# A change to a kernel

A Trainium2 kernel in raw Bass. Each change is traced through the code before it is run; then its result is given, and at the end why.

## The inputs

The reference program's inputs, by name, type and shape:

~~~text
L0_attn_x: float32 [4, 512, 128]
L0_attn_Wq: float32 [128, 128]
L0_attn_bq: float32 [128]
L0_attn_Wk: float32 [128, 128]
L0_attn_bk: float32 [128]
L0_attn_Wv: float32 [128, 128]
L0_attn_bv: float32 [128]
L0_attn_Wl: float32 [128, 128]
L0_attn_bl: float32 [128]
L0_attn_Wo: float32 [128, 128]
L0_attn_bo: float32 [128]
L0_ffn_W_r: float32 [128, 128]
L0_ffn_W_k: float32 [128, 128]
L0_ffn_W_v: float32 [128, 128]
L0_ffn_mu_r: float32 [128]
L0_ffn_mu_k: float32 [128]
~~~

## The kernel

This version passes the check below. Parts that the changes do not touch are left out, as marked.

~~~python
import concourse.bass as bass
from concourse import mybir
from contextlib import ExitStack
def sandwich_kernel(nc, x, Wq, bq, Wk, bk, Wv, bv, Wl, bl, Wo, bo, W_r, W_k, W_v, mu_r, mu_k, out):
    fp32 = mybir.dt.float32
    bf16 = mybir.dt.bfloat16
    u32 = mybir.dt.uint32
    ALU = mybir.AluOpType
    ACT = mybir.ActivationFunctionType
    AX = mybir.AxisListType
    ds = bass.ds
    NB, T, E = x.shape
    H = 16
    D = E // H
    P = 128
    NT = T // P
    GH = 4
    NG = H // GH
    BLK = NG * NT
    LEAD = 6
    PARTS = 3
    ROWS = PARTS * PARTS * D
    KMAX = 96
    KEXP = KMAX + PARTS
    QUAD = 32
    SCALE = float(D) ** -0.5
    EPS = 1e-5
    MINUS_ONES = 0xBF80BF80
    ctx = ExitStack()
    with ctx:
        def sb(name, shape, dt=fp32):
            return ctx.enter_context(nc.sbuf_tensor(name, shape, dt))
        def pb(name, shape, dt=fp32):
            return ctx.enter_context(nc.psum_tensor(name, shape, dt))
        def sem(name):
            return ctx.enter_context(nc.semaphore(name))
        CYC = 2 * PARTS - 1
        q_scr = nc.dram_tensor("q_scr", [NB, CYC, D, H, T], bf16, kind="Internal").ap()
        k_scr = nc.dram_tensor("k_scr", [NB, PARTS, D, H, T], bf16, kind="Internal").ap()
        ident = sb("ident", [P, P])
        ident_b = sb("ident_b", [P, P], bf16)
        w_in = sb("w_in", [P, 9, E])
        WQ, WK, WV, WL, WO, WR, WKF, WVF = range(8)
        w_T = sb("w_T", [P, 5, E])
        T_WK, T_WV, T_WR, T_WKF, T_WVF = range(5)
        w_kl = sb("w_kl", [P, 2, E])
        vec = sb("vec", [P, 8])
        V_BQ, V_BK, V_BV, V_BL, V_MR, V_MK = range(6)
# ... lines 49 to 52 left out
        bout = sb("bout", [P, NT, E])
        neghalf = sb("neghalf", [P, NT])
        eps = sb("eps", [P, NT])
        one = sb("one", [P, 1])
        minus = sb("minus", [P, NT])
        idle = sb("idle", [P, 1])
        x_all = sb("x_all", [P, NB, NT * E])
# ... lines 60 to 68 left out
        kf = sb("kf", [P, T])
# ... lines 70 to 72 left out
        QS = [sb(f"QS{g}", [P, GH, T], bf16) for g in range(NG)]
        KS = [sb(f"KS{g}", [P, GH, T], bf16) for g in range(NG)]
# ... lines 75 to 77 left out
        MC = GH * NT
# ... lines 79 to 81 left out
        o_sb = sb("o_sb", [P, T])
        rsum = sb("rsum", [P, NT, GH])
        oq = sb("oq", [P, NT, H, D])
        oT = sb("oT", [P, T])
        ysb = sb("ysb", [P, NT, E])
        st_y = sb("st_y", [P, NT, 6])
        mv_y = sb("mv_y", [P, NT, 2])
        ve_y = sb("ve_y", [P, NT])
        rs_y = sb("rs_y", [P, NT])
        nm_y = sb("nm_y", [P, NT])
        nb_y = sb("nb_y", [P, NT])
        zy = sb("zy", [P, NT, E])
        x1 = sb("x1", [P, NT, E])
        st_1 = sb("st_1", [P, NT, 6])
        mv_1 = sb("mv_1", [P, NT, 2])
        ve_1 = sb("ve_1", [P, NT])
        rs_1 = sb("rs_1", [P, NT])
        nm_1 = sb("nm_1", [P, NT])
        nb_1 = sb("nb_1", [P, NT])
        x1h = sb("x1h", [P, NT, E])
        xs = sb("xs", [P, 1 + T])
        dx = sb("dx", [P, T])
        xr = sb("xr", [P, T])
        xk = sb("xk", [P, T])
        krelu = sb("krelu", [P, T])
        kact = sb("kact", [P, T])
        er = sb("er", [P, NT * E])
        rr = sb("rr", [P, NT * E])
        f_sb = sb("f_sb", [P, NT, E])
        st_f = sb("st_f", [P, NT, 6])
        mv_f = sb("mv_f", [P, NT, 2])
        ve_f = sb("ve_f", [P, NT])
        rs_f = sb("rs_f", [P, NT])
        nm_f = sb("nm_f", [P, NT])
        nb_f = sb("nb_f", [P, NT])
        zf = sb("zf", [P, NT, E])
        out_sb = sb("out_sb", [P, NT, E])
        psA = pb("psA", [P, 2, 2, T])
        psB = pb("psB", [P, 2, T])
        psO = pb("psO", [P, T])
        psM = pb("psM", [P, T])
# ... lines 123 to 158 left out
        WW = CYC + PARTS
        ld = [sem(f"ld{g}") for g in range(NG)]
        LW = PARTS + 1
# ... lines 162 to 173 left out
        pv_done = sem("pv_done")
        o_tak = sem("o_tak")
        on_rdy = sem("on_rdy")
        o_rec = sem("o_rec")
        on_tak = sem("on_tak")
# ... lines 179 to 181 left out
        y_tak = sem("y_tak")
        y_st = sem("y_st")
        y_ve = sem("y_ve")
        y_rs = sem("y_rs")
        y_nm = sem("y_nm")
        y_nb = sem("y_nb")
        y_z = sem("y_z")
        x1_rdy = sem("x1_rdy")
        x1_st = sem("x1_st")
        x1_ve = sem("x1_ve")
        x1_rs = sem("x1_rs")
        x1_nm = sem("x1_nm")
        x1_nb = sem("x1_nb")
        x1_h = sem("x1_h")
        x1T_rdy = sem("x1T_rdy")
        x1T_tak = sem("x1T_tak")
        d_rdy = sem("d_rdy")
        xk_rdy = sem("xk_rdy")
        xr_rdy = sem("xr_rdy")
        kf_rdy = sem("kf_rdy")
        kf_tak = sem("kf_tak")
        ka_rdy = sem("ka_rdy")
        r_rdy = sem("r_rdy")
        r_tak = sem("r_tak")
        r_add = sem("r_add")
        r_rec = sem("r_rec")
        f_rdy = sem("f_rdy")
        f_tak = sem("f_tak")
        f_st = sem("f_st")
        f_ve = sem("f_ve")
        f_rs = sem("f_rs")
        f_nm = sem("f_nm")
        f_nb = sem("f_nb")
        f_z = sem("f_z")
        out_rdy = sem("out_rdy")
        out_wr = sem("out_wr")
        JOBS = [("F", "on-1", on_tak, NG, 0), ("M", "m1", m_tak, NG, 2), ("F", "oT", oT_tak, 1, 0),
                ("F", "y", y_tak, 1, 0), ("N", "on0", on_tak, NG, 1), ("M", "m2", m_tak, NG, 3),
                ("F", "x1T", x1T_tak, 1, 0), ("N", "on1", on_tak, NG, 2), ("M", "m3", m_tak, NG, 4),
                ("F", "kf", kf_tak, 1, 0), ("F", "r", r_tak, 1, 0), ("F", "f", f_tak, 1, 0),
                ("N", "on2", on_tak, NG, 3), ("L", "m4", m_tak, NG, 5)]
        def job_before(b, job, first, last):
            have = [j for j in JOBS if not (first and j[0] == "F") and not (last and j[0] == "L")]
            at = [j[1] for j in have].index(job)
            if not at:
                return m_tak, b * NG + 1
            _, _, taken, a, c = have[at - 1]
            return taken, b * a + c
        def later(n):
            return not isinstance(n, int) or n > 0
        TAIL = BLK - LEAD
        def score_bank(n, i, last):
            if last and n >= TAIL and i >= 2:
                return psA[:, 0, i - 2, :]
            return psB[:, i % 2, :]
        block = ctx.enter_context(nc.Block())
        @block.sync
        def _(sp):
            def load_x(b):
                sp.dma_start(x_all[:, b, :].rearrange("p (t c) -> p t c", t=NT),
                             x[b, :, :].rearrange("(t p) c -> p t c", p=P)).then_inc(s_xin[b], 16)
            load_x(0)
            for i, w in ((WQ, Wq), (WK, Wk), (WV, Wv), (WL, Wl)):
                sp.dma_start(w_in[:, i, :], w[:, :]).then_inc(s_w[i], 16)
            for i, v in ((V_BQ, bq), (V_BK, bk), (V_BV, bv), (V_BL, bl), (V_MR, mu_r), (V_MK, mu_k)):
                sp.dma_start(vec[:, i:i + 1], v.rearrange("(p a) -> p a", a=1)).then_inc(s_vec, 16)
            sp.dma_start(bo_row[:, :], bo.rearrange("(a n) -> a n", a=1)).then_inc(s_vec, 16)
            def write_parts(b):
                for scr, parts, slots, first, second, third in ((q_scr, qp, CYC, q_tak, q_p1, q_p2),
                                                                (k_scr, kp, PARTS, k_tak, k_p1, k_p2)):
                    for i, (made, count) in enumerate(((first, 2 * b + 2), (second, b + 1), (third, b + 1))):
                        sp.wait_ge(made, count)
                        for slot in range(i, slots, PARTS):
                            sp.dma_start(scr[b, slot, :, :, :].rearrange("d h n -> h d n"),
                                         parts[:, b % 2, i, :]).then_inc(qk_wr[b], 16)
            def load_group(b, g):
# ... lines 258 to 264 left out
                sp.dma_start(KS[g][0:ROWS, :, :].rearrange("p h n -> p (h n)"),
                             k_src.rearrange("a i d h n -> a (i d) (h n)")
                             .broadcast_to([PARTS, PARTS * D, GH * T])).then_inc(ld[g], 16)
            def put_maxima(n, g):
                sp.wait_ge(m_tak, n + 1)
                sp.dma_start(QS[g][KMAX:KEXP, :, :].rearrange("p h n -> p (h n)"),
                             mmT[:, :]).then_inc(m_in, 16)
            def store(b):
                sp.wait_ge(out_rdy, b + 1)
                sp.dma_start(out[ds(b, 1), :, :].rearrange("a (t p) c -> (a p) t c", p=P),
                             out_sb[:, :, :]).then_inc(out_wr, 16)
            for b in range(1, NB):
                load_x(b)
            write_parts(0)
            sp.wait_ge(qk_wr[0], 16 * WW)
            for g in range(NG):
                sp.wait_ge(s_padp, (1, 2, 5, 8)[g])
                if g < 2:
                    sp.wait_ge(s_padv, 2 * g + 2)
                load_group(0, g)
            write_parts(1)
            write_parts(2)
            put_maxima(0, 0)
            write_parts(3)
            for b in range(1, NB):
                sp.wait_ge(qk_wr[b], 16 * WW)
            def batch(b, first, last):
                for g in range(NG):
                    if g < NG - 1 or not last:
                        put_maxima(b * NG + (g + 1), (g + 1) % NG)
                    if not last:
                        sp.wait_ge(b_rdy, b * (BLK * GH) + GH * NT * (g + 1))
                        load_group(b + 1, g)
                if not first:
                    store(b - 1)
            batch(0, True, False)
            with sp.Fori(1, NB - 1) as i:
                batch(i, False, False)
            batch(NB - 1, False, True)
            store(NB - 1)
            sp.wait_ge(out_wr, 16 * NB)
        @block.gpsimd
        def _(pool):
            steps = [0]
            def link(ins):
                steps[0] += 1
                ins.then_inc(s_const, 1)
                pool.wait_ge(s_const, steps[0])
            link(nc.gpsimd.memset(ident[:, :], 0.0))
            link(nc.gpsimd.affine_select(out=ident[:, :], in_=ident[:, :], compare_op=ALU.not_equal,
                                         fill=1.0, base=0, pattern=[[-1, P]], channel_multiplier=1))
            nc.gpsimd.tensor_copy(ident_b[:, :], ident[:, :]).then_inc(s_ident, 1)
            for dst, value in ((neghalf, -0.5), (eps, EPS), (one, 1.0), (minus, -1.0)):
                last = nc.gpsimd.memset(dst[:, :], value)
            link(last)
            def copy(dst, src, free):
                return nc.gpsimd.tensor_tensor(dst, src, one[:, :].broadcast_to([P, free]), ALU.mult)
            def rstd_x(b):
                pool.wait_ge(x_st, (b + 1) * (2 * NT))
                nc.gpsimd.tensor_tensor(ve_x[:, b, :], mv_x[:, b, :, 1], eps[:, :],
                                        ALU.add).then_inc(x_ve, 1)
                pool.wait_ge(x_ve, b + 1)
                nc.gpsimd.tensor_tensor(rs_x[:, b, :], ve_x[:, b, :], neghalf[:, :],
                                        ALU.pow).then_inc(x_rs, 1)
            def scale_and_shift(b, stats, mv, ve, rs, nm, nb, v_sem, r_sem, m_sem, b_sem):
                pool.wait_ge(stats, (b + 1) * (2 * NT))
                nc.gpsimd.tensor_tensor(ve[:, :], mv[:, :, 1], eps[:, :], ALU.add).then_inc(v_sem, 1)
                nc.gpsimd.tensor_tensor(nm[:, :], mv[:, :, 0], minus[:, :], ALU.mult).then_inc(m_sem, 1)
                pool.wait_ge(v_sem, b + 1)
                nc.gpsimd.tensor_tensor(rs[:, :], ve[:, :], neghalf[:, :], ALU.pow).then_inc(r_sem, 1)
                pool.wait_ge(m_sem, b + 1)
                pool.wait_ge(r_sem, b + 1)
                nc.gpsimd.tensor_tensor(nb[:, :], nm[:, :], rs[:, :], ALU.mult).then_inc(b_sem, 1)
            def split_qk(b):
                for full, rest, parts, taken, r1, p2 in ((qf, qr, qp, q_tak, q_r1, q_p2),
                                                         (kf, kr, kp, k_tak, k_r1, k_p2)):
                    pool.wait_ge(taken, b * 2 + 2)
                    pool.wait_ge(p2, b)
                    nc.gpsimd.tensor_tensor(rest[:, :], full[:, :], parts[:, b % 2, 0, :],
                                            ALU.subtract).then_inc(r1, 1)
                for rest, parts, p1, p2 in ((qr, qp, q_p1, q_p2), (kr, kp, k_p1, k_p2)):
                    pool.wait_ge(p1, b + 1)
                    nc.gpsimd.tensor_tensor(parts[:, b % 2, 2, :], rest[:, :], parts[:, b % 2, 1, :],
                                            ALU.subtract).then_inc(p2, 1)
            def v_group(b, g, first):
                if not first:
                    pool.wait_ge(pv_done, b * BLK + (NT * (g + 1) - BLK))
                v = v_st[:, ds(b, 1), :].rearrange("p a (t h d) -> p (a t) h d", t=NT, h=H)
                nc.gpsimd.tensor_tensor(Vg[:, g, :, :, 0:D], v[:, :, GH * g:GH * (g + 1), :],
                                        one[:, :].unsqueeze(2).unsqueeze(3).broadcast_to([P, NT, GH, D]),
                                        ALU.mult).then_inc(vg_rdy, 1)
            pads = [0]
            def pad(ap, value):
                pads[0] += 1
                nc.gpsimd.memset(ap.rearrange("p h n -> p (h n)").bitcast(u32), value)\
                    .then_inc(s_padp, 1)
                pool.wait_ge(s_padp, pads[0])
            def split_maxima(n, g):
                pool.wait_ge(a_max, (n + 1) * (2 * NT))
                if later(n):
                    pool.wait_ge(m_rdy, n)
# ... lines 366 to 387 left out
            split_qk(1)
            pool.wait_ge(v_tak, 1)
            for g in range(NG):
                v_group(0, g, True)
# ... lines 392 to 394 left out
            def batch(b, first, last):
                if not first:
                    v_group(b, NG - 1, False)
                split_maxima(b * NG + 1, 1)
                if not first:
                    scale_and_shift(b - 1, y_st, mv_y, ve_y, rs_y, nm_y, nb_y, y_ve, y_rs, y_nm, y_nb)
                split_maxima(b * NG + 2, 2)
                if not first:
                    add_x(b - 1)
                if not last:
                    v_group(b + 1, 0, False)
                if not first:
                    scale_and_shift(b - 1, x1_st, mv_1, ve_1, rs_1, nm_1, nb_1, x1_ve, x1_rs, x1_nm,
                                    x1_nb)
                    subtract_previous(b - 1)
                if not last:
                    v_group(b + 1, 1, False)
                split_maxima(b * NG + 3, 3)
                if not first:
                    square(b - 1)
                if not last:
                    v_group(b + 1, 2, False)
                    split_maxima(b * NG + 4, 0)
                if not first:
                    finish(b - 1)
            def add_x(e):
                pool.wait_ge(y_z, e + 1)
                nc.gpsimd.tensor_tensor(x1[:, :, :].rearrange("p t c -> p (t c)"),
                                        x_all[:, ds(e, 1), :].rearrange("p a n -> p (a n)"),
                                        zy[:, :, :].rearrange("p t c -> p (t c)"),
                                        ALU.add).then_inc(x1_rdy, 1)
            def subtract_previous(e):
                pool.wait_ge(x1T_tak, e + 1)
                nc.gpsimd.tensor_tensor(dx[:, :], xs[:, 1:1 + T], xs[:, 0:T],
                                        ALU.subtract).then_inc(d_rdy, 1)
            def square(e):
                pool.wait_ge(kf_tak, e + 1)
                nc.gpsimd.tensor_tensor(kact[:, :], krelu[:, :], krelu[:, :],
                                        ALU.mult).then_inc(ka_rdy, 1)
            def finish(e):
                scale_and_shift(e, f_st, mv_f, ve_f, rs_f, nm_f, nb_f, f_ve, f_rs, f_nm, f_nb)
                pool.wait_ge(f_z, e + 1)
                if later(e):
                    pool.wait_ge(out_wr, e * 16)
                nc.gpsimd.tensor_tensor(out_sb[:, :, :], x1[:, :, :], zf[:, :, :],
                                        ALU.add).then_inc(out_rdy, 1)
            batch(0, True, False)
            with pool.Fori(1, NB - 1) as i:
                batch(i, False, False)
            batch(NB - 1, False, True)
            e = NB - 1
            scale_and_shift(e, y_st, mv_y, ve_y, rs_y, nm_y, nb_y, y_ve, y_rs, y_nm, y_nb)
            add_x(e)
            scale_and_shift(e, x1_st, mv_1, ve_1, rs_1, nm_1, nb_1, x1_ve, x1_rs, x1_nm, x1_nb)
            subtract_previous(e)
            square(e)
            finish(e)
        @block.scalar
        def _(act):
            for i, w in ((WO, Wo), (WR, W_r), (WKF, W_k), (WVF, W_v)):
                act.dma_start(w_in[:, i, :], w[:, :]).then_inc(s_w[i], 16)
            act.wait_ge(s_wt, 5)
            nc.scalar.copy(w_T[:, 0:4, :].rearrange("p a n -> p (a n)"), psA[:, 0, 0, :])\
                .then_inc(s_wtc, 1)
            nc.scalar.copy(w_T[:, 4, :], psA[:, 0, 1, 0:E]).then_inc(s_wtc, 1)
            def take_xT(b):
                act.wait_ge(xT_rdy, b + 1)
                if b >= 2:
                    act.wait_ge(v_rdy, b - 1)
                nc.scalar.copy(xhT[:, b % 2, :], psB[:, 0, :]).then_inc(xT_tak, 1)
            def take_parts(b, ps, full, parts, bias, ready, r1, taken):
                act.wait_ge(ready, b + 1)
                if b >= 1:
                    act.wait_ge(r1, b)
                if b >= 2:
                    act.wait_ge(qk_wr[b - 2], 16 * WW)
                nc.scalar.activation(full[:, :], ps[:, :], ACT.Identity, bias=bias).then_inc(taken, 1)
                nc.scalar.activation(parts[:, b % 2, 0, :], ps[:, :], ACT.Identity,
                                     bias=bias).then_inc(taken, 1)
            def take_q(b):
                take_parts(b, psO, qf, qp, vec[:, V_BQ:V_BQ + 1], q_rdy, q_r1, q_tak)
            def take_k(b):
                take_parts(b, psM, kf, kp, b_kl[:, 0:1], k_rdy, k_r1, k_tak)
            def second_part(b, rest, parts, r1, p1):
                act.wait_ge(r1, b + 1)
                nc.scalar.copy(parts[:, b % 2, 1, :], rest[:, :]).then_inc(p1, 1)
            def take_v(b):
                act.wait_ge(v_rdy, b + 1)
                nc.scalar.copy(v_st[:, b, :], psB[:, 1, :]).then_inc(v_tak, 1)
            take_xT(0)
            act.wait_ge(s_wkl, 2)
            nc.scalar.copy(w_kl[:, :, :].rearrange("p a n -> p (a n)"), psA[:, 1, 0, 0:2 * E])\
                .then_inc(s_wklc, 1)
            act.wait_ge(s_vec, 16 * 7)
            take_q(0)
            act.wait_ge(s_bklc, 2)
            take_k(0)
            take_v(0)
# ... lines 493 to 499 left out
            def take_maxima(n):
                act.wait_ge(m_rdy, n + 1)
                if later(n):
                    act.wait_ge(m_in, n * 16)
                nc.scalar.copy(mmT[:, :], psM_b[0:PARTS * MC, 0:P]).then_inc(m_tak, 1)
            def take_o(n):
                act.wait_ge(pv_done, (n + 1) * NT)
                if later(n):
                    act.wait_ge(on_rdy, n)
                nc.scalar.copy(o_sb[:, :], psO[:, :]).then_inc(o_tak, 1)
            def take_oT(e):
                act.wait_ge(oT_rdy, e + 1)
                nc.scalar.copy(oT[:, :], psM[:, :]).then_inc(oT_tak, 1)
            def take_x1T(e):
                act.wait_ge(x1T_rdy, e + 1)
                nc.scalar.copy(xs[:, 1:1 + T], psM[:, :]).then_inc(x1T_tak, 1)
            def take_kf(e):
                act.wait_ge(kf_rdy, e + 1)
                nc.scalar.activation(krelu[:, :], psM[:, :], ACT.Relu).then_inc(kf_tak, 1)
            def take_r(e):
                act.wait_ge(r_rdy, e + 1)
                nc.scalar.activation(er[:, :], psM[:, :], ACT.Exp, scale=-1.0).then_inc(r_tak, 1)
            take_maxima(0)
            def normalise_rows(e, src, dst, rs, nb, shifts, done, before):
                act.wait_ge(shifts, e + 1)
                if before is not None and later(e):
                    act.wait_ge(before, e)
                for t in range(NT):
                    last = nc.scalar.activation(dst[:, t, :], src[:, t, :], ACT.Identity,
                                                scale=rs[:, t:t + 1], bias=nb[:, t:t + 1])
                last.then_inc(done, 1)
            def normalise_y(e):
                normalise_rows(e, ysb, zy, rs_y, nb_y, y_nb, y_z, x1_rdy)
            def normalise_x1(e):
                normalise_rows(e, x1, x1h, rs_1, nb_1, x1_nb, x1_h, None)
            def normalise_f(e):
                normalise_rows(e, f_sb, zf, rs_f, nb_f, f_nb, f_z, out_rdy)
            def exponentials(b, n, i, last):
                act.wait_ge(b_rdy, b * (BLK * GH) + (n * GH + i + 1))
                if n >= 2 or later(b):
                    act.wait_ge(pv_done, b * BLK + (n - 1))
                nc.scalar.activation(pT[:, n % 2, i, :], score_bank(n, i, last), ACT.Exp,
                                     scale=SCALE).then_inc(e_rdy, 1)
            def batch(b, first, last):
                for n in range(BLK):
                    if n % NT == 1 and (n > 1 or not first):
                        take_o(b * NG + (n // NT - 1))
                    if n % NT == 3 and (n < 15 or not last):
                        take_maxima(b * NG + (n // NT + 1))
                    if n == 6 and not first:
                        normalise_y(b - 1)
                    if n == 8 and not first:
                        normalise_x1(b - 1)
                    if n == 9 and not first:
                        take_x1T(b - 1)
                    if n == 12 and not first:
                        take_r(b - 1)
                    exponentials(b, n, 0, last)
                    exponentials(b, n, 1, last)
                    if n == 3 and not first:
                        take_oT(b - 1)
                    if n == 11 and not first:
                        take_kf(b - 1)
                    exponentials(b, n, 2, last)
                    exponentials(b, n, 3, last)
                if not first:
                    normalise_f(b - 1)
            batch(0, True, False)
            with act.Fori(1, NB - 1) as i:
                batch(i, False, False)
            batch(NB - 1, False, True)
            take_o(NB * NG - 1)
            take_oT(NB - 1)
            normalise_y(NB - 1)
            normalise_x1(NB - 1)
            take_x1T(NB - 1)
            take_kf(NB - 1)
            take_r(NB - 1)
            normalise_f(NB - 1)
        @block.vector
        def _(dve):
            def stats(src, st, mv, s):
                for t in range(NT):
                    nc.vector.bn_stats(st[:, t, :], src(t)).then_inc(s[0], 1)
                dve.wait_ge(s[0], s[1] * (2 * NT) + NT)
                nc.vector.memset(idle[:, :], 0.0)
                for t in range(NT):
                    nc.vector.bn_aggr(mv[:, t, :], st[:, t, :]).then_inc(s[0], 1)
            def x_stats(b):
                dve.wait_ge(s_xin[b], 16)
                stats(lambda t: x_all[:, b, E * t:E * (t + 1)], st_x[:, b, :, :], mv_x[:, b, :, :], (x_st, b))
            def x_normalise(b):
                dve.wait_ge(x_rs, b + 1)
                for t in range(NT):
                    last = nc.vector.tensor_scalar(xh[:, b, t, :], x_all[:, b, E * t:E * (t + 1)],
                                                   mv_x[:, b, t, 0:1], rs_x[:, b, t:t + 1],
                                                   ALU.subtract, ALU.mult)
                last.then_inc(x_h, 1)
            def split_first(full, rest, parts, taken, r1, p1, p2):
                dve.wait_ge(taken, 2)
                nc.vector.tensor_tensor(rest[:, :], full[:, :], parts[:, 0, 0, :],
                                        ALU.subtract).then_inc(r1, 1)
                dve.wait_ge(r1, 1)
                nc.vector.tensor_copy(parts[:, 0, 1, :], rest[:, :]).then_inc(p1, 1)
                dve.wait_ge(p1, 1)
                nc.vector.tensor_tensor(parts[:, 0, 2, :], rest[:, :], parts[:, 0, 1, :],
                                        ALU.subtract).then_inc(p2, 1)
            def pad(ap, value):
                nc.vector.memset(ap.rearrange("p h n -> p (h n)").bitcast(u32), value)\
                    .then_inc(s_padv, 1)
# ... lines 610 to 612 left out
            pad(KS[0][KMAX:KEXP, :, :], MINUS_ONES)
            dve.wait_ge(s_vec, 16 * 7)
            dve.wait_ge(s_bkl, 2)
            nc.vector.tensor_tensor(b_kl[:, 0:1], psA[:, 1, 1, 0:1], vec[:, V_BL:V_BL + 1],
                                    ALU.add).then_inc(s_bklc, 1)
            nc.vector.tensor_tensor(b_kl[:, 1:2], psA[:, 1, 1, 1:2], vec[:, V_BL:V_BL + 1],
                                    ALU.add).then_inc(s_bklc, 1)
            split_first(qf, qr, qp, q_tak, q_r1, q_p1, q_p2)
            dve.wait_ge(s_bklc, 2)
            nc.vector.tensor_copy(bvl_wide[:, :], b_kl[:, 1:2].broadcast_to([P, P])).then_inc(s_wide, 1)
            split_first(kf, kr, kp, k_tak, k_r1, k_p1, k_p2)
            x_stats(1)
# ... lines 625 to 630 left out
            x_normalise(3)
            dve.wait_ge(s_bo, 1)
            for t in range(NT):
                last = nc.vector.tensor_copy(bout[:, t, :], psA[:, 1, 1, 0:E])
            last.then_inc(s_boc, 1)
            def maxima(group, a, g, h, u, free):
                dve.wait_ge(a_rdy, a * 2 + (u + 1))
                if h == 0 and u == 0 and free:
                    dve.wait_ge(m_p2, group - 1)
                c = NT * h + 2 * u
                nc.vector.tensor_reduce(out=mx[:, g % 2, c:c + 2], in_=psA[:, u, :, :],
                                        axis=AX.X, op=ALU.max).then_inc(a_max, 1)
            def normalise(b, g, wait_oq):
                n = b * NG + g
                dve.wait_ge(on_rdy, n + 1)
                o = psM[:, :].rearrange("p (t h c) -> p t h c", t=NT, h=GH)
                nc.vector.reciprocal(rsum[:, :, :], o[:, :, :, D]).then_inc(o_rec, 1)
                dve.wait_ge(o_rec, n + 1)
                if wait_oq:
                    dve.wait_ge(oT_rdy, b)
                nc.vector.tensor_tensor(oq[:, :, GH * g:GH * (g + 1), :], o[:, :, :, 0:D],
                                        rsum[:, :, :].unsqueeze(3).broadcast_to([P, NT, GH, D]),
                                        ALU.mult).then_inc(on_tak, 1)
# ... lines 654 to 656 left out
            def take_y(e):
                dve.wait_ge(y_rdy, e + 1)
                nc.vector.tensor_tensor(ysb[:, :, :].rearrange("p t c -> p (t c)"), psM[:, :],
                                        bout[:, :, :].rearrange("p t c -> p (t c)"),
                                        ALU.add).then_inc(y_tak, 1)
                dve.wait_ge(y_tak, e + 1)
            def y_stats(e):
                stats(lambda t: ysb[:, t, :], st_y, mv_y, (y_st, e))
            def x1_stats(e):
                dve.wait_ge(x1_rdy, e + 1)
                stats(lambda t: x1[:, t, :], st_1, mv_1, (x1_st, e))
            def mix(e, dst, mu, s):
                dve.wait_ge(d_rdy, e + 1)
                nc.vector.scalar_tensor_tensor(out=dst[:, :], in0=dx[:, :], scalar=vec[:, mu:mu + 1],
                                               in1=xs[:, 0:T], op0=ALU.mult, op1=ALU.add).then_inc(s, 1)
            def sigmoid_sum(e):
                dve.wait_ge(r_tak, e + 1)
                nc.vector.tensor_scalar(rr[:, :], er[:, :], 1.0, None, ALU.add).then_inc(r_add, 1)
                dve.wait_ge(r_add, e + 1)
            def take_f(e):
                dve.wait_ge(f_rdy, e + 1)
                dve.wait_ge(r_rec, (e + 1) * NT)
                nc.vector.tensor_tensor(f_sb[:, :, :].rearrange("p t c -> p (t c)"), psM[:, :],
                                        er[:, :], ALU.mult).then_inc(f_tak, 1)
                dve.wait_ge(f_tak, e + 1)
            def f_stats(e):
                stats(lambda t: f_sb[:, t, :], st_f, mv_f, (f_st, e))
            def sigmoid_part(e, t):
                nc.vector.reciprocal(er[:, E * t:E * (t + 1)], rr[:, E * t:E * (t + 1)])\
                    .then_inc(r_rec, 1)
            def batch(b, first, last):
                for n in range(BLK):
                    ahead = n + LEAD
                    g, h = ahead // GH % NG, ahead % GH
                    if n == 2 and not first:
                        normalise(b - 1, NG - 1, False)
                    if n == 4 and not first:
                        take_y(b - 1)
                    if n in (6, 10):
                        normalise(b, n // NT - 1, n == 6 and not first)
                    if n == 14:
                        if not first:
                            take_f(b - 1)
                        normalise(b, 2, False)
                    if ahead < BLK or not last:
                        maxima(b * NG + ahead // GH, b * BLK + ahead, g, h, 0, ahead >= 2 * GH or not first)
                    if n == 12 and not first:
                        sigmoid_sum(b - 1)
                        sigmoid_part(b - 1, 0)
                    if n == 13 and not first:
                        sigmoid_part(b - 1, 2)
                    if ahead < BLK or not last:
                        maxima(b * NG + ahead // GH, b * BLK + ahead, g, h, 1, False)
                    if n == 4 and not first:
                        y_stats(b - 1)
                    if n == 6 and not first:
                        x1_stats(b - 1)
                    if n == 10 and not first:
                        mix(b - 1, xk, V_MK, xk_rdy)
                        mix(b - 1, xr, V_MR, xr_rdy)
                    if n == 12 and not first:
                        sigmoid_part(b - 1, 1)
                    if n == 13 and not first:
                        sigmoid_part(b - 1, 3)
                    if n == 14 and not first:
                        f_stats(b - 1)
            batch(0, True, False)
            with dve.Fori(1, NB - 1) as i:
                batch(i, False, False)
            batch(NB - 1, False, True)
            e = NB - 1
            normalise(e, NG - 1, False)
            take_y(e)
            y_stats(e)
            x1_stats(e)
            mix(e, xk, V_MK, xk_rdy)
            mix(e, xr, V_MR, xr_rdy)
            sigmoid_sum(e)
            for t in range(NT):
                sigmoid_part(e, t)
            take_f(e)
            f_stats(e)
        @block.tensor
        def _(pe):
            pe.wait_ge(s_ident, 1)
            for j, i in ((T_WK, WK), (T_WV, WV), (T_WR, WR), (T_WKF, WKF), (T_WVF, WVF)):
                pe.wait_ge(s_w[i], 16)
                nc.tensor.transpose(psA[:, 0, j // 4, E * (j % 4):E * (j % 4 + 1)], w_in[:, i, :],
                                    ident[:, :]).then_inc(s_wt, 1)
            def product_by_tile(lhs, rhs, ready):
                for t in range(NT):
                    last = nc.tensor.matmul(psM[:, E * t:E * (t + 1)], lhs[:, P * t:P * (t + 1)], rhs,
                                            start=True, stop=True)
                last.then_inc(ready, 1)
            def transposes(src, ready):
                for t in range(NT):
                    last = nc.tensor.transpose(psM[:, P * t:P * (t + 1)], src(t), ident[:, :])
                last.then_inc(ready, 1)
            def job_xT(e):
                pe.wait_ge(x_h, e + 1)
                for t in range(NT):
                    last = nc.tensor.transpose(psB[:, 0, P * t:P * (t + 1)], xh[:, e, t, :], ident[:, :])
                last.then_inc(xT_rdy, 1)
            def job_q(e):
                pe.wait_ge(xT_tak, e + 1)
                if e:
                    pe.wait_ge(q_tak, 2 * e)
                nc.tensor.matmul(psO[:, :], w_in[:, WQ, :], xhT[:, e % 2, :], start=True, stop=True)\
                    .then_inc(q_rdy, 1)
            def job_k(e):
                if e:
                    pe.wait_ge(k_tak, 2 * e)
                nc.tensor.matmul(psM[:, :], w_kl[:, 0, :], xhT[:, e % 2, :], start=True, stop=True)\
                    .then_inc(k_rdy, 1)
            def job_v(e):
                if e:
                    pe.wait_ge(v_tak, e)
                for t in range(NT):
                    last = nc.tensor.matmul(psB[:, 1, E * t:E * (t + 1)], xhT[:, e % 2, P * t:P * (t + 1)],
                                            w_kl[:, 1, :], start=True, stop=True)
                last.then_inc(v_rdy, 1)
            def job_m(n):
                pe.wait_ge(m_p2, n + 1)
                nc.tensor.transpose(psM_b[:, 0:P], mm[:, :], ident_b[:, :]).then_inc(m_rdy, 1)
            def job_on(n):
                pe.wait_ge(o_tak, n + 1)
                transposes(lambda t: o_sb[:, P * t:P * (t + 1)], on_rdy)
            def job_oT(e):
                pe.wait_ge(on_tak, (e + 1) * NG)
                transposes(lambda t: oq[:, t, :, :].rearrange("p h d -> p (h d)"), oT_rdy)
            def job_y(e):
                pe.wait_ge(oT_tak, e + 1)
                product_by_tile(oT, w_in[:, WO, :], y_rdy)
            def job_x1T(e):
                pe.wait_ge(x1_h, e + 1)
                transposes(lambda t: x1h[:, t, :], x1T_rdy)
            def job_kf(e):
                pe.wait_ge(xk_rdy, e + 1)
                nc.tensor.matmul(psM[:, :], w_T[:, T_WKF, :], xk[:, :], start=True, stop=True)\
                    .then_inc(kf_rdy, 1)
            def job_r(e):
                pe.wait_ge(xr_rdy, e + 1)
                product_by_tile(xr, w_T[:, T_WR, :], r_rdy)
            def job_f(e):
                pe.wait_ge(ka_rdy, e + 1)
                product_by_tile(kact, w_T[:, T_WVF, :], f_rdy)
# ... lines 803 to 826 left out
            def times_v(b, n, later_group):
                g, t = n // NT % NG, n % NT
                if t == 0:
                    pe.wait_ge(vg_rdy, b * NG + (n // NT + 1))
                    if later_group:
                        pe.wait_ge(o_tak, b * NG + n // NT)
                pe.wait_ge(e_rdy, b * (BLK * GH) + GH * (n + 1))
                for i in range(GH):
                    last = nc.tensor.matmul(psO[QUAD * i:QUAD * (i + 1), :], Vg[:, g, t, i, :],
                                            pT[:, n % 2, i, :], start=(t == 0), stop=(t == NT - 1))
                last.then_inc(pv_done, 1)
# ... lines 838 to 877 left out
            def batch(b, first, last):
                def job(name, do):
                    pe.wait_ge(*job_before(b, name, first, last))
                    do()
                for n in range(BLK):
                    scores_for_exponentials(b, n, 0, n > 0 or not first, last)
                    scores_for_exponentials(b, n, 1, n > 0 or not first, last)
                    if n == 3 and not first:
                        job("oT", lambda: job_oT(b - 1))
                    if n == 11 and not first:
                        job("kf", lambda: job_kf(b - 1))
                    if n == 14:
                        job("on2", lambda: job_on(b * NG + 2))
                    ahead = n + LEAD
                    if ahead < BLK or not last:
                        for u in range(2):
                            scores_for_maxima(b + ahead // BLK, b * BLK + ahead, ahead // GH % NG,
                                              ahead % GH, u, True)
                    scores_for_exponentials(b, n, 2, True, last)
                    scores_for_exponentials(b, n, 3, True, last)
                    if n or not first:
                        times_v_before(b, n, first)
                    if n == 1 and not first:
                        job("on-1", lambda: job_on(b * NG - 1))
                    if n in (2, 6, 10):
                        job(f"m{n // NT + 1}", lambda: job_m(b * NG + (n // NT + 1)))
                    if n == 3 and not first:
                        job("y", lambda: job_y(b - 1))
                    if n in (5, 9):
                        job(f"on{n // NT - 1}", lambda: job_on(b * NG + (n // NT - 1)))
                    if n == 8 and not first:
                        job("x1T", lambda: job_x1T(b - 1))
                    if n == 11 and not first:
                        job("r", lambda: job_r(b - 1))
                    if n == 13 and not first:
                        job("f", lambda: job_f(b - 1))
                    if n == 14 and not last:
                        job("m4", lambda: job_m(b * NG + NG))
            def times_v_before(b, n, first):
                if n:
                    times_v(b, n - 1, n > 1 or not first)
                else:
                    times_v(b - 1, BLK - 1, True)
            batch(0, True, False)
            with pe.Fori(1, NB - 1) as i:
                batch(i, False, False)
            batch(NB - 1, False, True)
            e = NB - 1
            times_v(e, BLK - 1, True)
            pe.wait_ge(on_tak, NG * e + 3)
            job_on(NG * e + 3)
            job_oT(e)
            job_y(e)
            pe.wait_ge(y_tak, e + 1)
            job_x1T(e)
            job_kf(e)
            pe.wait_ge(kf_tak, e + 1)
            job_r(e)
            pe.wait_ge(r_tak, e + 1)
            job_f(e)
_INS = ["x", "Wq", "bq", "Wk", "bk", "Wv", "bv", "Wl", "bl", "Wo", "bo"]
_FFN = ["W_r", "W_k", "W_v", "mu_r", "mu_k"]
def kernel(**inputs):
    import numpy as _np
    import concourse.bacc as _bacc
    from concourse import mybir as _mybir
    from concourse.bass_utils import run_bass_kernel_spmd as _run
    nc = _bacc.Bacc("TRN2", target_bir_lowering=False, num_devices=1)
    arrays, args = {}, []
    for name in ["L0_attn_" + n for n in _INS] + ["L0_ffn_" + n for n in _FFN]:
        a = _np.ascontiguousarray(inputs[name])
        arrays[f"in_{name}_dram"] = a
        args.append(nc.dram_tensor(f"in_{name}_dram", a.shape, _mybir.dt.from_np(a.dtype),
                                   kind="ExternalInput").ap())
    shape = inputs["L0_attn_x"].shape
    args.append(nc.dram_tensor("out_dram", shape, _mybir.dt.float32, kind="ExternalOutput").ap())
    sandwich_kernel(nc, *args)
    r = _run(nc, [arrays], core_ids=[0])
    return r.results[0]["out_dram"]
~~~

## The check

Each version is built for the chip and then run in the instruction-level simulator with its race detector on. The run must end, and the outputs must be finite and agree with the reference within bounds. A version can fail by a data race, a semaphore race, a deadlock, NaN or inf, wrong values, a read of memory that it has not written, or a refusal by the build. The simulator fills memory that was never written with NaN and refuses most reads of bytes that still belong to an earlier tile.

## Change 1, to the kernel above

~~~diff
--- before.py
+++ after.py
@@ -215,6 +215,50 @@
         f_z = sem("f_z")
         out_rdy = sem("out_rdy")
         out_wr = sem("out_wr")
+        HALF = NT // 2
+        z_o = sem("z_o")
+        z_on = sem("z_on")
+        z_rec = sem("z_rec")
+        z_oq = sem("z_oq")
+        z_oT = sem("z_oT")
+        z_oTc = sem("z_oTc")
+        z_yp = sem("z_yp")
+        z_y = sem("z_y")
+        z_yst = sem("z_yst")
+        z_yve = sem("z_yve")
+        z_yrs = sem("z_yrs")
+        z_yc = sem("z_yc")
+        z_x1 = sem("z_x1")
+        z_1st = sem("z_1st")
+        z_1ve = sem("z_1ve")
+        z_1rs = sem("z_1rs")
+        z_1h = sem("z_1h")
+        z_xT = sem("z_xT")
+        z_xs = sem("z_xs")
+        z_d = sem("z_d")
+        z_xr = sem("z_xr")
+        z_xk = sem("z_xk")
+        z_r = sem("z_r")
+        z_kf = sem("z_kf")
+        z_er = sem("z_er")
+        z_add = sem("z_add")
+        z_relu = sem("z_relu")
+        z_ka = sem("z_ka")
+        z_gate = sem("z_gate")
+        z_fp = sem("z_fp")
+        z_f = sem("z_f")
+        z_fst = sem("z_fst")
+        z_fve = sem("z_fve")
+        z_frs = sem("z_frs")
+        z_fc = sem("z_fc")
+        z_out = sem("z_out")
+        z_wr = sem("z_wr")
+        z_bank = {"on": psA[:, 0, 0, :], "oT": psA[:, 0, 1, :], "y": psA[:, 1, 0, :],
+                  "x1T": psA[:, 1, 1, :], "r": psB[:, 0, :], "kf": psB[:, 1, :], "f": psM[:, :]}
+        def z_cols(u):
+            return slice(HALF * P * u, HALF * P * (u + 1))
+        def z_tiles(u):
+            return range(HALF * u, HALF * (u + 1))
         JOBS = [("F", "on-1", on_tak, NG, 0), ("M", "m1", m_tak, NG, 2), ("F", "oT", oT_tak, 1, 0),
                 ("F", "y", y_tak, 1, 0), ("N", "on0", on_tak, NG, 1), ("M", "m2", m_tak, NG, 3),
                 ("F", "x1T", x1T_tak, 1, 0), ("N", "on1", on_tak, NG, 2), ("M", "m3", m_tak, NG, 4),
@@ -301,8 +345,12 @@
             with sp.Fori(1, NB - 1) as i:
                 batch(i, False, False)
             batch(NB - 1, False, True)
-            store(NB - 1)
-            sp.wait_ge(out_wr, 16 * NB)
+            for u in range(2):
+                sp.wait_ge(z_out, u + 1)
+                sp.dma_start(out[NB - 1, z_cols(u), :].rearrange("(t p) c -> p t c", p=P),
+                             out_sb[:, HALF * u:HALF * (u + 1), :]).then_inc(z_wr, 16)
+            sp.wait_ge(out_wr, 16 * (NB - 1))
+            sp.wait_ge(z_wr, 16 * 2)
         @block.gpsimd
         def _(pool):
             steps = [0]
@@ -442,13 +490,22 @@
             with pool.Fori(1, NB - 1) as i:
                 batch(i, False, False)
             batch(NB - 1, False, True)
-            e = NB - 1
-            scale_and_shift(e, y_st, mv_y, ve_y, rs_y, nm_y, nb_y, y_ve, y_rs, y_nm, y_nb)
-            add_x(e)
-            scale_and_shift(e, x1_st, mv_1, ve_1, rs_1, nm_1, nb_1, x1_ve, x1_rs, x1_nm, x1_nb)
-            subtract_previous(e)
-            square(e)
-            finish(e)
+            def z_rstd(u, stats, mv, ve, rs, v_sem, r_sem):
+                h = slice(HALF * u, HALF * (u + 1))
+                pool.wait_ge(stats, 2 * HALF * (u + 1))
+                nc.gpsimd.tensor_tensor(ve[:, h], mv[:, h, 1], eps[:, h], ALU.add).then_inc(v_sem, 1)
+                pool.wait_ge(v_sem, u + 1)
+                nc.gpsimd.tensor_tensor(rs[:, h], ve[:, h], neghalf[:, h], ALU.pow).then_inc(r_sem, 1)
+            for u in range(2):
+                z_rstd(u, z_yst, mv_y, ve_y, rs_y, z_yve, z_yrs)
+            for u in range(2):
+                z_rstd(u, z_1st, mv_1, ve_1, rs_1, z_1ve, z_1rs)
+            for u in range(2):
+                pool.wait_ge(z_relu, u + 1)
+                nc.gpsimd.tensor_tensor(kact[:, z_cols(u)], krelu[:, z_cols(u)], krelu[:, z_cols(u)],
+                                        ALU.mult).then_inc(z_ka, 1)
+            for u in range(2):
+                z_rstd(u, z_fst, mv_f, ve_f, rs_f, z_fve, z_frs)
         @block.scalar
         def _(act):
             for i, w in ((WO, Wo), (WR, W_r), (WKF, W_k), (WVF, W_v)):
@@ -568,14 +625,26 @@
             with act.Fori(1, NB - 1) as i:
                 batch(i, False, False)
             batch(NB - 1, False, True)
-            take_o(NB * NG - 1)
-            take_oT(NB - 1)
-            normalise_y(NB - 1)
-            normalise_x1(NB - 1)
-            take_x1T(NB - 1)
-            take_kf(NB - 1)
-            take_r(NB - 1)
-            normalise_f(NB - 1)
+            act.wait_ge(pv_done, NB * BLK)
+            act.wait_ge(on_rdy, NB * NG - 1)
+            nc.scalar.copy(o_sb[:, z_cols(1)], psO[:, z_cols(1)]).then_inc(z_o, 1)
+            for u in range(2):
+                act.wait_ge(z_oT, u + 1)
+                nc.scalar.copy(oT[:, z_cols(u)], z_bank["oT"][:, z_cols(u)]).then_inc(z_oTc, 1)
+            for u in range(2):
+                act.wait_ge(z_xT, u + 1)
+                nc.scalar.copy(xs[:, 1 + HALF * P * u:1 + HALF * P * (u + 1)],
+                               z_bank["x1T"][:, z_cols(u)]).then_inc(z_xs, 1)
+            for u in range(2):
+                act.wait_ge(z_r, u + 1)
+                nc.scalar.activation(er[:, z_cols(u)], z_bank["r"][:, z_cols(u)], ACT.Exp,
+                                     scale=-1.0).then_inc(z_er, 1)
+                act.wait_ge(z_er, u + 1)
+                nc.scalar.activation(rr[:, z_cols(u)], er[:, z_cols(u)], ACT.Identity,
+                                     bias=one[:, :]).then_inc(z_add, 1)
+                act.wait_ge(z_kf, u + 1)
+                nc.scalar.activation(krelu[:, z_cols(u)], z_bank["kf"][:, z_cols(u)],
+                                     ACT.Relu).then_inc(z_relu, 1)
         @block.vector
         def _(dve):
             def stats(src, st, mv, s):
@@ -725,17 +794,99 @@
                 batch(i, False, False)
             batch(NB - 1, False, True)
             e = NB - 1
-            normalise(e, NG - 1, False)
-            take_y(e)
-            y_stats(e)
-            x1_stats(e)
-            mix(e, xk, V_MK, xk_rdy)
-            mix(e, xr, V_MR, xr_rdy)
-            sigmoid_sum(e)
-            for t in range(NT):
-                sigmoid_part(e, t)
-            take_f(e)
-            f_stats(e)
+            def z_normalise(u):
+                dve.wait_ge(z_on, u + 1)
+                h = slice(HALF * u, HALF * (u + 1))
+                o = z_bank["on"][:, z_cols(u)].rearrange("p (t h c) -> p t h c", t=HALF, h=GH)
+                nc.vector.reciprocal(rsum[:, h, :], o[:, :, :, D]).then_inc(z_rec, 1)
+                dve.wait_ge(z_rec, u + 1)
+                nc.vector.tensor_tensor(oq[:, h, GH * (NG - 1):H, :], o[:, :, :, 0:D],
+                                        rsum[:, h, :].unsqueeze(3).broadcast_to([P, HALF, GH, D]),
+                                        ALU.mult).then_inc(z_oq, 1)
+            def z_stats(u, src, st, mv, s):
+                for t in z_tiles(u):
+                    nc.vector.bn_stats(st[:, t, :], src[:, t, :]).then_inc(s, 1)
+                dve.wait_ge(s, 2 * HALF * u + HALF)
+                for t in z_tiles(u):
+                    nc.vector.bn_aggr(mv[:, t, :], st[:, t, :]).then_inc(s, 1)
+            def z_take_y(u):
+                dve.wait_ge(z_yp, u + 1)
+                h = slice(HALF * u, HALF * (u + 1))
+                nc.vector.tensor_tensor(ysb[:, h, :].rearrange("p t c -> p (t c)"),
+                                        z_bank["y"][:, z_cols(u)],
+                                        bout[:, h, :].rearrange("p t c -> p (t c)"),
+                                        ALU.add).then_inc(z_y, 1)
+                dve.wait_ge(z_y, u + 1)
+                z_stats(u, ysb, st_y, mv_y, z_yst)
+            def z_centre(u, src, dst, mv, stats, done):
+                dve.wait_ge(stats, 2 * HALF * (u + 1))
+                for t in z_tiles(u):
+                    last = nc.vector.tensor_scalar(dst[:, t, :], src[:, t, :], mv[:, t, 0:1], None,
+                                                   ALU.subtract)
+                last.then_inc(done, 1)
+            def z_scale_add(u, src, rs, other, dst, centred, scales, done):
+                dve.wait_ge(centred, u + 1)
+                dve.wait_ge(scales, u + 1)
+                for t in z_tiles(u):
+                    last = nc.vector.scalar_tensor_tensor(out=dst[:, t, :], in0=src[:, t, :],
+                                                          scalar=rs[:, t:t + 1], in1=other(t),
+                                                          op0=ALU.mult, op1=ALU.add)
+                last.then_inc(done, 1)
+            def z_take_x1(u):
+                z_scale_add(u, zy, rs_y, lambda t: x_all[:, e, E * t:E * (t + 1)], x1, z_yc, z_yrs, z_x1)
+                dve.wait_ge(z_x1, u + 1)
+                z_stats(u, x1, st_1, mv_1, z_1st)
+            def z_normalise_x1(u):
+                dve.wait_ge(z_1rs, u + 1)
+                for t in z_tiles(u):
+                    last = nc.vector.tensor_scalar(x1h[:, t, :], x1[:, t, :], mv_1[:, t, 0:1],
+                                                   rs_1[:, t:t + 1], ALU.subtract, ALU.mult)
+                last.then_inc(z_1h, 1)
+            def z_mix(u):
+                dve.wait_ge(z_xs, u + 1)
+                now = slice(1 + HALF * P * u, 1 + HALF * P * (u + 1))
+                nc.vector.tensor_tensor(dx[:, z_cols(u)], xs[:, now], xs[:, z_cols(u)],
+                                        ALU.subtract).then_inc(z_d, 1)
+                dve.wait_ge(z_d, u + 1)
+                for dst, mu, s in ((xr, V_MR, z_xr), (xk, V_MK, z_xk)):
+                    nc.vector.scalar_tensor_tensor(out=dst[:, z_cols(u)], in0=dx[:, z_cols(u)],
+                                                   scalar=vec[:, mu:mu + 1], in1=xs[:, z_cols(u)],
+                                                   op0=ALU.mult, op1=ALU.add).then_inc(s, 1)
+            def z_take_gate(u):
+                dve.wait_ge(z_add, u + 1)
+                nc.vector.reciprocal(er[:, z_cols(u)], rr[:, z_cols(u)]).then_inc(z_gate, 1)
+            def z_take_f(u):
+                dve.wait_ge(z_fp, u + 1)
+                dve.wait_ge(z_gate, u + 1)
+                h = slice(HALF * u, HALF * (u + 1))
+                nc.vector.tensor_tensor(f_sb[:, h, :].rearrange("p t c -> p (t c)"),
+                                        z_bank["f"][:, z_cols(u)], er[:, z_cols(u)],
+                                        ALU.mult).then_inc(z_f, 1)
+                dve.wait_ge(z_f, u + 1)
+                z_stats(u, f_sb, st_f, mv_f, z_fst)
+            dve.wait_ge(pv_done, NB * BLK)
+            nc.vector.tensor_copy(o_sb[:, z_cols(0)], psO[:, z_cols(0)]).then_inc(z_o, 1)
+            z_normalise(0)
+            z_normalise(1)
+            z_take_y(0)
+            z_centre(0, ysb, zy, mv_y, z_yst, z_yc)
+            z_take_y(1)
+            z_take_x1(0)
+            z_centre(1, ysb, zy, mv_y, z_yst, z_yc)
+            z_take_x1(1)
+            z_normalise_x1(0)
+            z_mix(0)
+            z_normalise_x1(1)
+            z_mix(1)
+            z_take_gate(0)
+            z_take_gate(1)
+            z_take_f(0)
+            z_centre(0, f_sb, zf, mv_f, z_fst, z_fc)
+            z_take_f(1)
+            dve.wait_ge(out_wr, 16 * (NB - 1))
+            z_scale_add(0, zf, rs_f, lambda t: x1[:, t, :], out_sb, z_fc, z_frs, z_out)
+            z_centre(1, f_sb, zf, mv_f, z_fst, z_fc)
+            z_scale_add(1, zf, rs_f, lambda t: x1[:, t, :], out_sb, z_fc, z_frs, z_out)
         @block.tensor
         def _(pe):
             pe.wait_ge(s_ident, 1)
@@ -924,17 +1075,36 @@
             batch(NB - 1, False, True)
             e = NB - 1
             times_v(e, BLK - 1, True)
-            pe.wait_ge(on_tak, NG * e + 3)
-            job_on(NG * e + 3)
-            job_oT(e)
-            job_y(e)
-            pe.wait_ge(y_tak, e + 1)
-            job_x1T(e)
-            job_kf(e)
-            pe.wait_ge(kf_tak, e + 1)
-            job_r(e)
-            pe.wait_ge(r_tak, e + 1)
-            job_f(e)
+            def z_transposes(u, bank, src, ready):
+                for t in z_tiles(u):
+                    last = nc.tensor.transpose(z_bank[bank][:, P * t:P * (t + 1)], src(t), ident[:, :])
+                last.then_inc(ready, 1)
+            def z_product_by_tile(u, bank, lhs, rhs, ready):
+                for t in z_tiles(u):
+                    last = nc.tensor.matmul(z_bank[bank][:, E * t:E * (t + 1)],
+                                            lhs[:, P * t:P * (t + 1)], rhs, start=True, stop=True)
+                last.then_inc(ready, 1)
+            pe.wait_ge(z_o, 2)
+            for u in range(2):
+                z_transposes(u, "on", lambda t: o_sb[:, P * t:P * (t + 1)], z_on)
+            for u in range(2):
+                pe.wait_ge(z_oq, u + 1)
+                z_transposes(u, "oT", lambda t: oq[:, t, :, :].rearrange("p h d -> p (h d)"), z_oT)
+            for u in range(2):
+                pe.wait_ge(z_oTc, u + 1)
+                z_product_by_tile(u, "y", oT, w_in[:, WO, :], z_yp)
+            for u in range(2):
+                pe.wait_ge(z_1h, u + 1)
+                z_transposes(u, "x1T", lambda t: x1h[:, t, :], z_xT)
+            for u in range(2):
+                pe.wait_ge(z_xr, u + 1)
+                z_product_by_tile(u, "r", xr, w_T[:, T_WR, :], z_r)
+                pe.wait_ge(z_xk, u + 1)
+                nc.tensor.matmul(z_bank["kf"][:, z_cols(u)], w_T[:, T_WKF, :], xk[:, z_cols(u)],
+                                 start=True, stop=True).then_inc(z_kf, 1)
+            for u in range(2):
+                pe.wait_ge(z_ka, u + 1)
+                z_product_by_tile(u, "f", kact, w_T[:, T_WVF, :], z_fp)
 _INS = ["x", "Wq", "bq", "Wk", "bk", "Wv", "bv", "Wl", "bl", "Wo", "bo"]
 _FFN = ["W_r", "W_k", "W_v", "mu_r", "mu_k"]
 def kernel(**inputs):
~~~

### Trace

1. The diff, hunk by hunk.
 - Declarations: 37 `z_` semaphores, `HALF = NT // 2` = 2, and `z_bank`, which names whole banks: "on" psA[0,0], "oT" psA[0,1], "y" psA[1,0], "x1T" psA[1,1], "r" psB[0], "kf" psB[1], "f" psM. `z_cols(u)` is columns 0:256 or 256:512, and `z_tiles(u)` is tiles 0,1 or 2,3.
 - sync: the last store becomes two, waiting on z_out and counting z_wr.
 - gpsimd: the tail becomes `z_rstd` for y, x1 and f, plus two half squares.
 - scalar: half copies of psO, oT and x1T, then Exp, add-one and Relu halves.
 - vector: the other half of psO, then normalise, stats, centring, scale-and-add, mix, gate and f in halves.
 - tensor: the tail's transposes and products go into `z_bank` in halves.

2. Shapes. `psA` is [P, 2, 2, T] fp32. The tail uses four E-wide tiles per T, with E = P = 128, so T = 512. One [P, T] row is 2048 bytes, exactly one PSUM bank. `psA`, `psB`, `psO` and `psM` then take 4+2+1+1 = 8 banks. Each `z_bank` entry is one bank, and both halves of an entry lie in that same bank.

3. Are the banks free when the tail first writes them? The last batch puts scores in psA[0,0] and psA[0,1] for n = 10..15. The PE's `times_v(e, 15)` waits for e_rdy at all 64 exponentials of that batch, so those banks and psB have been read. The last maxima reads precede normalise(e, 2) on the vector queue and, through a_max, feed the last maxima that scores need. psM was last read in normalise(e, 2), before the vector engine's z_o increment. `pe.wait_ge(z_o, 2)` requires that increment. Reuse of old contents is ordered.

4. Is `z_o` a sound semaphore? Vector adds one and scalar adds one. The only wait is for the total, 2, so neither increment alone can meet it. The scalar wait `on_rdy >= NB * NG - 1` matches the jobs 0..NB*NG-2. Vector passed the same value in normalise(e, 2), so overwriting o_sb columns 0:256 comes after the PE's earlier reads.

5. What do the two o_sb copies do in psO? Both wait for `pv_done >= NB * BLK`, and scalar also for `on_rdy`. Vector then reads `psO[:, z_cols(0)]` and scalar reads `psO[:, z_cols(1)]`. Nothing orders one against the other. The bytes are disjoint, but the bank and all four quadrants are shared. The Trainium skill's page on PSUM states that two engines on one bank and quadrant at once raise PSUM_COLLISION, read against read and disjoint columns included. This is a possible bank conflict; a detector that ignores two reads would let it through.

6. The "on" bank. The PE runs
 `for u in range(2): z_transposes(u, "on", ...)` with no wait between the trips. Trip 0 writes columns 0:256 and increments z_on to 1. Trip 1 at once writes columns 256:512 of psA[0,0]. Vector's `dve.wait_ge(z_on, u + 1)` with u = 0 passes at 1, and `nc.vector.reciprocal(rsum[:, h, :], o[:, :, :, D])` reads columns of the same bank. Is there a line that makes trip 1 wait for that read, or the read wait for trip 1? The next PE wait, `z_oq`, comes after both trips, and vector asks for z_on 2 only in z_normalise(1). No such line exists. A PE write and a vector read of one bank are unordered on all 128 partitions. By bytes they are disjoint.

7. Does the same pattern recur?
 - "oT": the PE waits for z_oq 2 and writes half 1; scalar, after z_oT 1, copies half 0. Scalar's copy and the PE's second pair share psA[0,1] unordered.
 - "y": the second product waits for z_oTc 2, while vector's z_take_y(0) needs only z_yp 1.
 - "x1T": the PE's half 1 waits for z_1h 2. Vector makes that after z_mix(0), which waits for z_xs 1, so scalar's read of half 0 is finished. This one is ordered.
 - "r" and "kf": the second PE trip waits for z_xr 2 from z_mix(1), which needs z_xs 2 only. Scalar may be reading half 0 of "r" or "kf" then.
 - "f": half 1 waits for z_ka 2, while vector reads half 0 after z_fp 1.
 Five banks therefore have an unordered PE write beside a reader. The printed old code kept whole-bank handoffs: `last.then_inc` after all tiles, and `job_before` for psM.

8. Counts for a deadlock. For y statistics, u = 0 makes 2 increments, waits for 2, then makes 2 more (4). For u = 1 the wait is 2*2+2 = 6 and the end is 8. Pool's `2 * HALF * (u + 1)` asks for 4 and 8. The order on vector is take_y(0), centre(0), take_y(1), take_x1(0); the last needs z_yrs 1, which pool makes from 4. The x1 and f chains have the same form. PE waits z_xr, then z_xk, and vector makes xr before xk. Every wait has a reachable producer.

9. Removed waits and buffer reuse. `ysb` and `zy` of batch e-1 were released through y_z and x1_rdy, which vector met in x1_stats(e-1). `x1` and `zf` were last read in pool's finish(e-1), before z_rstd on pool's queue; vector's overwrites follow z_yrs and z_ka in turn. `out_sb` is guarded by `dve.wait_ge(out_wr, 16 * (NB - 1))`. `er` is written by scalar, read under z_er, and overwritten by vector after z_add. These close.

10. The shift boundary. z_mix(1) reads xs 256:512 and 257:513. Column 256 is the last one scalar wrote for half 0, and z_xs 2 covers both copies. z_mix(0) also needs column 0, whose initial write is not printed but was needed before as well.

11. Operands. Scalar's `bias=one[:, :]` is a [P,1] SBUF operand. Vector's psum operations take one PSUM tensor input each. Pool touches only SBUF. Output halves are 256 rows each, and sync waits for z_wr 32. SBUF gains nothing, since no `sb` is added. Visible semaphores plus 37 plausibly stay within the 256 on the core, of which some are reserved, though the full list is not printed.

12. Weighing. The arithmetic, buffer handoffs and wait counts hold. The fault that stands is the half-bank pipelining: first the two reads of psO, and with a write involved, the PE's second "on" pair against vector's reciprocal. The forecast is a PSUM bank conflict reported as a data race. The doubt is whether the detector works by bank or by bytes, since by bytes nothing overlaps.

Verdict before the run: it fails with a data race (chance of passing: 35 in 100).

### Result

The version failed with a data race.

~~~text
PsumBankConflict: PSUM bank conflict (core 0): Activation READ(psO) and the earlier DVE READ(psO) both use PSUM bank 6, partitions 0-31, and nothing orders them: the earlier instruction is DVE instruction #336 and engine Activation is only synchronized with DVE instructions through #335.
Prior Instruction I-2290 : DVE TensorCopy wait:S[pv_done]>=64 out=[dt.float32@o_sb_set:[[512, 128], [1, 256]]] in=[dt.float32@psO_set:[[512, 128], [1, 256]]]  update:S[z_o]++1
Current Instruction I-1672 : ACT TensorCopy wait:S[on_rdy]>=15 out=[dt.float32@o_sb_set+256:[[512, 128], [1, 256]]] in=[dt.float32@psO_set+256:[[512, 128], [1, 256]]]  update:S[z_o]++1
~~~

## Trying a fix

Step 5 found it: vector's earlier `z_o` copy (I-2290, DVE #336) and scalar's (I-1672) read disjoint halves of psO, bank 6, partitions 0-31; Activation is synchronized only through #335. Steps 6 and 7 name the same slip elsewhere, so separate banks per half are supplied too.

~~~diff
--- before.py
+++ after.py
@@ -254,6 +254,9 @@
         z_out = sem("z_out")
         z_wr = sem("z_wr")
-        z_bank = {"on": psA[:, 0, 0, :], "oT": psA[:, 0, 1, :], "y": psA[:, 1, 0, :],
-                  "x1T": psA[:, 1, 1, :], "r": psB[:, 0, :], "kf": psB[:, 1, :], "f": psM[:, :]}
+        z_pair0 = (psA[:, 0, 0, :], psA[:, 0, 1, :])
+        z_pair1 = (psA[:, 1, 0, :], psA[:, 1, 1, :])
+        z_pair2 = (psB[:, 0, :], psB[:, 1, :])
+        z_bank = {"on": z_pair0, "oT": z_pair1, "y": z_pair2, "x1T": (psM[:, :], psM[:, :]),
+                  "r": z_pair0, "kf": z_pair1, "f": z_pair2}
         def z_cols(u):
             return slice(HALF * P * u, HALF * P * (u + 1))
@@ -628,15 +631,16 @@
             act.wait_ge(pv_done, NB * BLK)
             act.wait_ge(on_rdy, NB * NG - 1)
+            act.wait_ge(z_o, 1)
             nc.scalar.copy(o_sb[:, z_cols(1)], psO[:, z_cols(1)]).then_inc(z_o, 1)
             for u in range(2):
                 act.wait_ge(z_oT, u + 1)
-                nc.scalar.copy(oT[:, z_cols(u)], z_bank["oT"][:, z_cols(u)]).then_inc(z_oTc, 1)
+                nc.scalar.copy(oT[:, z_cols(u)], z_bank["oT"][u][:, z_cols(u)]).then_inc(z_oTc, 1)
             for u in range(2):
                 act.wait_ge(z_xT, u + 1)
                 nc.scalar.copy(xs[:, 1 + HALF * P * u:1 + HALF * P * (u + 1)],
-                               z_bank["x1T"][:, z_cols(u)]).then_inc(z_xs, 1)
+                               z_bank["x1T"][u][:, z_cols(u)]).then_inc(z_xs, 1)
             for u in range(2):
                 act.wait_ge(z_r, u + 1)
-                nc.scalar.activation(er[:, z_cols(u)], z_bank["r"][:, z_cols(u)], ACT.Exp,
+                nc.scalar.activation(er[:, z_cols(u)], z_bank["r"][u][:, z_cols(u)], ACT.Exp,
                                      scale=-1.0).then_inc(z_er, 1)
                 act.wait_ge(z_er, u + 1)
@@ -644,5 +648,5 @@
                                      bias=one[:, :]).then_inc(z_add, 1)
                 act.wait_ge(z_kf, u + 1)
-                nc.scalar.activation(krelu[:, z_cols(u)], z_bank["kf"][:, z_cols(u)],
+                nc.scalar.activation(krelu[:, z_cols(u)], z_bank["kf"][u][:, z_cols(u)],
                                      ACT.Relu).then_inc(z_relu, 1)
         @block.vector
@@ -798,5 +802,5 @@
                 dve.wait_ge(z_on, u + 1)
                 h = slice(HALF * u, HALF * (u + 1))
-                o = z_bank["on"][:, z_cols(u)].rearrange("p (t h c) -> p t h c", t=HALF, h=GH)
+                o = z_bank["on"][u][:, z_cols(u)].rearrange("p (t h c) -> p t h c", t=HALF, h=GH)
                 nc.vector.reciprocal(rsum[:, h, :], o[:, :, :, D]).then_inc(z_rec, 1)
                 dve.wait_ge(z_rec, u + 1)
@@ -814,5 +818,5 @@
                 h = slice(HALF * u, HALF * (u + 1))
                 nc.vector.tensor_tensor(ysb[:, h, :].rearrange("p t c -> p (t c)"),
-                                        z_bank["y"][:, z_cols(u)],
+                                        z_bank["y"][u][:, z_cols(u)],
                                         bout[:, h, :].rearrange("p t c -> p (t c)"),
                                         ALU.add).then_inc(z_y, 1)
@@ -861,5 +865,5 @@
                 h = slice(HALF * u, HALF * (u + 1))
                 nc.vector.tensor_tensor(f_sb[:, h, :].rearrange("p t c -> p (t c)"),
-                                        z_bank["f"][:, z_cols(u)], er[:, z_cols(u)],
+                                        z_bank["f"][u][:, z_cols(u)], er[:, z_cols(u)],
                                         ALU.mult).then_inc(z_f, 1)
                 dve.wait_ge(z_f, u + 1)
@@ -1078,9 +1082,9 @@
             def z_transposes(u, bank, src, ready):
                 for t in z_tiles(u):
-                    last = nc.tensor.transpose(z_bank[bank][:, P * t:P * (t + 1)], src(t), ident[:, :])
+                    last = nc.tensor.transpose(z_bank[bank][u][:, P * t:P * (t + 1)], src(t), ident[:, :])
                 last.then_inc(ready, 1)
             def z_product_by_tile(u, bank, lhs, rhs, ready):
                 for t in z_tiles(u):
-                    last = nc.tensor.matmul(z_bank[bank][:, E * t:E * (t + 1)],
+                    last = nc.tensor.matmul(z_bank[bank][u][:, E * t:E * (t + 1)],
                                             lhs[:, P * t:P * (t + 1)], rhs, start=True, stop=True)
                 last.then_inc(ready, 1)
@@ -1101,5 +1105,5 @@
                 z_product_by_tile(u, "r", xr, w_T[:, T_WR, :], z_r)
                 pe.wait_ge(z_xk, u + 1)
-                nc.tensor.matmul(z_bank["kf"][:, z_cols(u)], w_T[:, T_WKF, :], xk[:, z_cols(u)],
+                nc.tensor.matmul(z_bank["kf"][u][:, z_cols(u)], w_T[:, T_WKF, :], xk[:, z_cols(u)],
                                  start=True, stop=True).then_inc(z_kf, 1)
             for u in range(2):
~~~

Scalar's new wait for `z_o` 1 follows vector's psO read. Each concurrent half now has its own bank, while x1T keeps psM, ordered through `z_1h` 2. Reuse by r, kf and f follows `z_xr` 1, after vector read on and y and after `z_oTc` 2. No allocation or circular wait is added. The remaining risk is a hidden buffer race or a left-out line. Chance of passing: 84 in 100.

The patched version passed the check.

The pass confirms that ordered psO reads and separate half banks satisfy the check; the patched version was not run on a chip. It cures the fault and gives up the overlap of the two psO copies. The bank hunks were not tested alone. The forecast's "x1T keeps psM" is false: x1T moved there from `psA[:, 1, 1, :]`. PE still waits for `z_o` 2 before the first "on" half, though value 1 now marks vector's half ready.

## Why change 1 failed

The deciding rule comes from the message and the Trainium skill's PSUM page: two engines on one bank and quadrant conflict unless ordered, read against read and disjoint columns included.

The old tail had one reader, `take_o`, on scalar.

A chip would be harmed when the reads overlap, which is likely as both are released by the same `pv_done` value. The page reports a PSUM_COLLISION error and mostly wrong data for the readers.

The trace in hindsight. Step 5 decided it, naming the exact pair and the quadrant rule; the numbers in steps 1 and 8 recount, including 37 semaphores and the waits of 4, 6 and 8. The result settles the doubt in steps 5 and 12: the detector works by bank and counts two reads. Steps 6 and 7 name a second fault, PE half-writes beside readers of "on", "oT", "y", "r", "kf" and "f". No run showed it alone, since the first conflict stopped the check. The patched version gives those halves separate banks; both x1T halves share psM, ordered as step 7 says. Step 11's semaphore total rested on left-out lines.

To carry over. When work on one PSUM bank is split by columns between engines, or pipelined in halves, check that a semaphore orders every pair of accesses from different engines on the same bank and quadrant, two reads included.
